# A change to a kernel

A Trainium2 kernel in Tile. Each change is traced through the code before it is run; then its result is given, and at the end why.

## The inputs

The reference program's inputs, by name, type and shape:

~~~text
x: float32 [1, 256, 512]
ctx_1024: float32 [1, 25088, 512]
L0_xattn_Wq: float32 [128, 512]
L0_xattn_bq: float32 [128]
L0_xattn_Wk: float32 [128, 512]
L0_xattn_bk: float32 [128]
L0_xattn_Wv: float32 [512, 512]
L0_xattn_bv: float32 [512]
L0_attn_W_kv_down: float32 [512, 128]
L0_attn_W_k_up: float32 [128, 512]
L0_attn_W_v_up: float32 [128, 512]
L0_attn_W_q: float32 [512, 512]
L0_attn_W_q_rope: float32 [512, 32]
L0_attn_W_k_rope: float32 [128, 32]
L0_attn_W_o: float32 [512, 512]
L0_ffn_gate_w: float32 [8, 512]
L0_ffn_wg: float32 [8, 512, 128]
L0_ffn_wu: float32 [8, 512, 128]
L0_ffn_wd: float32 [8, 128, 512]
~~~

## The kernel

This version passes the check below.

~~~python
import math
from contextlib import ExitStack
import numpy as np
import concourse.bass as bass
import concourse.tile as tile
from concourse import mybir
from concourse.masks import make_identity
from concourse._compat import with_exitstack
F32 = mybir.dt.float32
F32R = mybir.dt.float32r
BF16 = mybir.dt.bfloat16
AF = mybir.ActivationFunctionType
ALU = mybir.AluOpType
AX = mybir.AxisListType
PSUM = bass.MemoryType.PSUM
DRAM = bass.MemoryType.DRAM
P = 128
T = 256
D = 512
KD = D // P
NKEY = 25088
CK = 512
NCH = NKEY // CK
NT = CK // P
E = 8
NH = 16
LAG = 2
MASKED = -3.0e38
def in_order(tc):
    last = {}
    why = mybir.DependencyInfo(mybir.DependencyClass.NoSync, mybir.DependencyReason.DATA)
    for i in list(tc.nc.cur_bb.bb.instructions):
        if i.engine not in (mybir.EngineType.PE, mybir.EngineType.Activation, mybir.EngineType.DVE):
            continue
        if i.engine in last:
            tc.add_manual_dep(i, last[i.engine], why, reason="in_order")
        last[i.engine] = i.name
@with_exitstack
def body(ctx, tc, a, out, nch=NCH):
    nc = tc.nc
    mm = nc.tensor.matmul
    copy, vcopy, tt2 = nc.scalar.copy, nc.vector.tensor_copy, nc.vector.tensor_tensor
    sb = ctx.enter_context(tc.tile_pool(name="sb", bufs=1))
    psum = ctx.enter_context(tc.tile_pool(name="psum", bufs=1, space=PSUM))
    dram = ctx.enter_context(tc.tile_pool(name="dram", bufs=1, space=DRAM))
    def f(t):
        return t.bitcast(F32)
    def split(hi, lo, src):
        copy(hi, src)
        tt2(lo, src, f(hi), ALU.subtract)
    def mm3(ps, ahi, alo, bhi, blo, first, last):
        mm(ps, lhsT=ahi, rhs=bhi, start=first, stop=False)
        mm(ps, lhsT=ahi, rhs=blo, start=False, stop=False)
        mm(ps, lhsT=alo, rhs=bhi, start=False, stop=last)
    def pair(name, shape, tag=None, bufs=1):
        return [sb.tile(shape, F32R, tag=f"{tag or name}{i}", name=f"{name}_{i}", bufs=bufs) for i in range(2)]
    def bank(name):
        return psum.tile([P, D], F32, tag="b", name=name, bufs=6)
    def tmp(name):
        return sb.tile([P, D], F32, tag="tmp", name=name, bufs=2)
    def toks(t):
        return slice(t * P, (t + 1) * P)
    ident = sb.tile([P, P], F32, name="ident")
    make_identity(nc, ident)
    half = sb.tile([P, 1], F32, name="half")
    nc.gpsimd.memset(half, -0.5)
    ones = sb.tile([P, 1], F32, name="ones")
    nc.gpsimd.memset(ones, 1.0)
    x_sb = [sb.tile([P, D], F32, tag=f"x{t}", name=f"x_sb{t}") for t in range(2)]
    bq = sb.tile([P, 1], F32, name="bq")
    bk = sb.tile([P, 1], F32, name="bk")
    bv = sb.tile([P, D], F32, name="bv")
    rows = sb.tile([P, 2], F32, name="rows")
    zacc = sb.tile([P, 2, T], F32, name="zacc")
    nc.vector.memset(zacc, 0.0)
    wv = pair("wv", [P, KD * D], "wvo")
    plain = {"wkvd": D, "wqr": 4 * 64, "wkr": 64, "wku": D, "wvu": D, "wq2": KD * D, "gate": KD * E}
    pw = {n: sb.tile([P, w], F32, name=n) for n, w in plain.items()}
    trig = sb.tile([64, T], F32, name="trig")
    spill = {n: dram.tile([P, 2 * w], F32, name=f"sp_{n}") for n, w in (("wo", KD * D), ("gu", E * 2 * D), ("dn", E * D))}
    todo = [("wv", at, None, at) for at in range(0, KD * D, D)]
    todo += [("gu", at, 2 * D, at // (2 * D) * 4 * D + at % (2 * D)) for at in range(0, E * 2 * D, D)]
    todo += [("dn", at, D, 2 * at) for at in range(0, E * D, D)]
    todo += [("wo", at, KD * D, at) for at in range(0, KD * D, D)]
    mask = sb.tile([P, P], F32, name="mask")
    nc.gpsimd.memset(mask, 0.0)
    nc.gpsimd.affine_select(out=mask, in_=mask, compare_op=ALU.is_ge, fill=MASKED, base=0, pattern=[[-1, P]],
                            channel_multiplier=1)
    identr = sb.tile([P, P], F32R, name="identr")
    vcopy(identr, ident)
    iota8 = sb.tile([P, E], F32, name="iota8")
    nc.gpsimd.iota(iota8, pattern=[[1, E]], base=-E, channel_multiplier=0, allow_small_or_imprecise_dtypes=True)
    def layernorm(xn, x, tag):
        s6 = sb.tile([P, nc.vector.BN_STATS_DIM], F32, tag="s6", name=f"s6{tag}", bufs=2)
        mv = sb.tile([P, 2], F32, tag="mv", name=f"mv{tag}", bufs=2)
        rs = sb.tile([P, 1], F32, tag="rs", name=f"rs{tag}", bufs=2)
        nc.vector.bn_stats(s6, x)
        nc.vector.bn_aggr(mv, s6)
        nc.vector.tensor_scalar(rs, mv[:, 1:2], 1e-5, None, ALU.add)
        nc.gpsimd.tensor_tensor(rs, rs, half, ALU.pow)
        nc.vector.tensor_scalar(xn, x, mv[:, 0:1], rs, ALU.subtract, ALU.mult)
    def transposed(ps, src):
        for j in range(KD):
            nc.tensor.transpose(ps[:, toks(j)], src[:, toks(j)], ident)
        return ps.rearrange("p (j t) -> p j t", j=KD)
    rT, rN, sT, sN, kp, zz = {}, {}, {}, {}, {}, {}
    def load_T(c, cut=1):
        rT[c] = sb.tile([P, KD, CK], F32, tag="rT", name=f"rT{c}", bufs=2)
        for j in range(0, KD, KD // cut):
            s = slice(j, j + KD // cut)
            nc.sync.dma_start(rT[c][:, s, :], a["ctxT"][c, :, s, :])
    def load_N(c):
        rN[c] = sb.tile([P, NT, D], F32, tag="rN", name=f"rN{c}", bufs=2)
        nc.sync.dma_start(rN[c], a["ctxN"][c])
    def split_T(c, cut=1):
        sT[c] = [sb.tile([P, KD, CK], F32R, tag=f"T{i}", name=f"T{i}_{c}", bufs=2 - i) for i in range(2)]
        r = rT.pop(c)
        for j in range(0, KD, KD // cut):
            s = slice(j, j + KD // cut)
            split(sT[c][0][:, s, :], sT[c][1][:, s, :], r[:, s, :])
    def split_N(c):
        sN[c] = pair(f"N{c}", [P, NT, D], "N", 2)
        split(*sN[c], rN.pop(c))
    def kp_mm(c):
        th, tl = sT.pop(c)
        kp[c] = ps = bank(f"kp_ps{c}")
        for j in range(KD):
            mm3(ps, wk[0][:, toks(j)], wk[1][:, toks(j)], th[:, j, :], tl[:, j, :], j == 0, j == KD - 1)
    def kp_out(c):
        ps, kp[c] = kp[c], pair(f"kp{c}", [P, CK], "kp", 2)
        nc.scalar.activation(kp[c][0], ps, AF.Identity, bias=bk)
        nc.vector.scalar_tensor_tensor(kp[c][1], ps, bk, f(kp[c][0]), ALU.add, ALU.subtract)
    def scores(c, p):
        ps = bank(f"sc{c}_{p}").rearrange("p (i t) -> p i t", i=2)
        for i in range(2):
            t = toks(2 * p + i)
            mm3(ps[:, i, :], kp[c][0][:, t], kp[c][1][:, t], qp[0], qp[1], True, True)
        z = sb.tile([P, 2, T], F32, tag="z", name=f"z{c}_{p}", bufs=2)
        nc.scalar.activation(z, ps, AF.Sigmoid, scale=1.0 / math.sqrt(128.0))
        zz[c, p] = pair(f"z{c}_{p}", [P, 2, T], "z", 2 * LAG)
        tt2(zacc, zacc, z, ALU.add)
        split(*zz[c, p], z)
    def av(c, t, q):
        zh, zl = zz[c, t // 2]
        nh, nl = sN[c]
        mm3(acc[q], zh[:, t % 2, toks(q)], zl[:, t % 2, toks(q)], nh[:, t, :], nl[:, t, :],
            c == 0 and t == 0, c == nch - 1 and t == NT - 1)
    def prepare(n):
        for _ in range(min(n, len(todo))):
            name, at, apart, to = todo.pop(0)
            r = sb.tile([P, D], F32, tag="wr", name=f"r_{name}{at}", bufs=2)
            nc.sync.dma_start(r, a[name][:, at:at + D])
            if name == "wv":
                split(wv[0][:, at:at + D], wv[1][:, at:at + D], r)
                continue
            hl = pair(f"w_{name}{at}", [P, D], "w", 2)
            split(*hl, r)
            for i in range(2):
                nc.sync.dma_start(spill[name][:, to + i * apart:to + i * apart + D], f(hl[i]))
    def load_split(n, tag):
        r = sb.tile([P, D], F32, tag="wr", name=f"{n}_r", bufs=2)
        nc.sync.dma_start(r, a[n])
        return r, pair(n, [P, D], tag)
    for t in range(2):
        nc.sync.dma_start(x_sb[t], a["x"][:, t, :])
    wk_r, wk = load_split("wk", "wk")
    load_T(0, 4)
    wq_r, wq = load_split("wq", "at")
    nc.sync.dma_start(bq, a["bq"])
    nc.sync.dma_start(bk, a["bk"])
    load_N(0)
    load_T(1)
    load_N(1)
    nc.sync.dma_start(bv, a["bv"])
    acc = [psum.tile([P, D], F32, tag=f"acc{q}", name=f"acc{q}") for q in range(2)]
    xh, xl = pair("xa", [P, KD, T], "oh")
    xn = [tmp(f"xa{tt}") for tt in range(2)]
    for tt in range(2):
        layernorm(xn[tt], x_sb[tt], f"a{tt}")
    split(*wk, wk_r)
    split_T(0, 4)
    kp_mm(0)
    for tt in range(2):
        split(xh[:, :, toks(tt)], xl[:, :, toks(tt)], transposed(bank(f"xa_ps{tt}"), xn[tt]))
    split(*wq, wq_r)
    qp = pair("qp", [P, T])
    ps = bank("qp_ps")[:, :T]
    for j in range(KD):
        mm3(ps, wq[0][:, toks(j)], wq[1][:, toks(j)], xh[:, j, :], xl[:, j, :], j == 0, j == KD - 1)
    nc.scalar.activation(qp[0], ps, AF.Identity, bias=bq)
    nc.vector.scalar_tensor_tensor(qp[1], ps, bq, f(qp[0]), ALU.add, ALU.subtract)
    kp_out(0)
    split_N(0)
    scores(0, 0)
    scores(0, 1)
    split_T(1)
    per = -(-len(todo) // max(1, nch - 5))
    late = []
    for c in range(nch):
        nx = c + 1 < nch
        now = (0, 1) if c < nch - LAG else (0,)
        if c >= nch - LAG:
            late += [(c, t) for t in range(NT)]
        if c + 2 < nch:
            load_T(c + 2)
            load_N(c + 2)
        if nx:
            kp_mm(c + 1)
            split_N(c + 1)
            kp_out(c + 1)
        if c >= 2:
            prepare(per)
        if c + 2 < nch:
            split_T(c + 2)
        for t in range(NT):
            for q in now:
                av(c, t, q)
            if nx and t in (1, 2):
                scores(c + 1, t - 1)
        if c == 1:
            for n in plain:
                nc.sync.dma_start(pw[n], a[n])
            nc.sync.dma_start(trig, a["trig"])
    prepare(len(todo))
    zs = tmp("zs")[:, :T]
    tt2(zs, zacc[:, 0, :], zacc[:, 1, :], ALU.add)
    ps = bank("rows_ps")
    for tt in range(2):
        mm(ps[:, tt:tt + 1], lhsT=zs[:, toks(tt)], rhs=ones, start=True, stop=True)
    vcopy(rows, ps[:, 0:2])
    for tt in range(2):
        nc.vector.scalar_tensor_tensor(x_sb[tt], bv, rows[:, tt:tt + 1], x_sb[tt], ALU.mult, ALU.add)
    x1 = [sb.tile([P, D], F32, name=f"x1{t}") for t in range(2)]
    x2 = [None, None]
    xT = [sb.tile([P, KD, P], F32, tag=f"xT{t}", name=f"xT{t}") for t in range(2)]
    yT = [None, None]
    oh, ol = pair("o", [P, KD, T], "oh")
    xn = [None, None]
    kbd = [sb.tile([P, 2, 4, T], F32, tag="rT", name=f"kbd{i}", bufs=2) for i in range(2)]
    for i in range(2):
        nc.gpsimd.memset(kbd[i], 0.0)
    kr = sb.tile([32, T], F32, name="kr")
    rm = [pair(f"rm{tt}", [P, P * (tt + 1)]) for tt in range(2)]
    sums = sb.tile([P, 2, NH], F32, name="sums")
    gu, dn = [None] * E, [None] * E
    def load_gu(e, tag, bufs):
        gu[e] = sb.tile([P, 2, 2 * D], F32R, tag=tag, name=f"gu{e}", bufs=bufs)
        nc.sync.dma_start(f(gu[e]), spill["gu"][:, e * 4 * D:(e + 1) * 4 * D].rearrange("p (i w) -> p i w", i=2))
    def load_dn(e, tag, bufs):
        dn[e] = pair(f"dn{e}", [P, D], tag, bufs)
        for i in range(2):
            nc.sync.dma_start(f(dn[e][i]), spill["dn"][:, (2 * e + i) * D:(2 * e + i + 1) * D])
    for e, (tag, bufs) in enumerate((("T0", 2), ("T0", 2), ("T1", 1), ("rN", 2), ("rN", 2))):
        load_gu(e, tag, bufs)
    for e, tag in enumerate(("w", "w", "kp", "kp")):
        load_dn(e, tag, 2)
    def O1(tt):
        o = tmp(f"o{tt}")
        copy(o, acc[tt])
        return o
    def O2(tt, o):
        split(oh[:, :, toks(tt)], ol[:, :, toks(tt)], transposed(bank(f"o_ps{tt}"), o))
    def V(tt):
        ps = bank(f"v_ps{tt}")
        for j in range(KD):
            w = slice(j * D, (j + 1) * D)
            mm3(ps, oh[:, j, toks(tt)], ol[:, j, toks(tt)], wv[0][:, w], wv[1][:, w], j == 0, j == KD - 1)
        tt2(x1[tt], ps, x_sb[tt], ALU.add)
        xn[tt] = tmp(f"xb{tt}")
        layernorm(xn[tt], x1[tt], f"b{tt}")
    def X(tt):
        copy(xT[tt], transposed(bank(f"xb_ps{tt}"), xn[tt]))
    def prod(ps, tt, w):
        for j in range(KD):
            mm(ps, lhsT=w(j), rhs=xT[tt][:, j, :], start=j == 0, stop=j == KD - 1)
    def rotated(n, dst, ps, tt):
        c = sb.tile([32, P], F32, tag="rc", name=f"rc{n}{tt}")
        s = sb.tile([32, P], F32, tag="rsn", name=f"rsn{n}{tt}")
        tt2(c, ps[0:32], trig[0:32, toks(tt)], ALU.mult)
        tt2(s, ps[32:64], trig[32:64, toks(tt)], ALU.mult)
        tt2(dst, c, s, ALU.add)
    ckv, qr = [None] * 2, [None] * 2
    def CKV(tt):
        ps = bank(f"ckv_ps{tt}")[:, 0:P]
        prod(ps, tt, lambda j: pw["wkvd"][:, toks(j)])
        ckv[tt] = sb.tile([P, P], F32, name=f"ckv{tt}")
        copy(ckv[tt], ps)
    def QR(tt):
        ps = bank(f"qr_ps{tt}")[0:64, 0:P]
        prod(ps, tt, lambda j: pw["wqr"][:, 64 * j:64 * (j + 1)])
        qr[tt] = sb.tile([32, P], F32, name=f"qr{tt}")
        rotated("q", qr[tt], ps, tt)
    def KR(tt):
        ps = bank(f"kr_ps{tt}")[0:64, 0:P]
        mm(ps, lhsT=pw["wkr"], rhs=ckv[tt], start=True, stop=True)
        rotated("k", kr[:, toks(tt)], ps, tt)
    def K(tt):
        ps = bank(f"k_ps{tt}").rearrange("p (h g t) -> p h g t", h=2, g=2)
        for g in range(KD):
            mm(ps[:, g // 2, g % 2, :], lhsT=pw["wku"][:, toks(g)], rhs=ckv[tt], start=True, stop=True)
        for h in range(2):
            for j in range(4):
                r = slice(32 * j, 32 * j + 32)
                (copy if j % 2 else vcopy)(kbd[h][r, :, j, toks(tt)], ps[r, h])
    def VS(tt):
        ps = bank(f"vs_ps{tt}")
        mm(ps, lhsT=ckv[tt], rhs=pw["wvu"], start=True, stop=True)
        copy(vs[:, tt, :], ps)
    qps = [None, None]
    def Q(tt, g):
        if g == 0:
            qps[tt] = bank(f"q_ps{tt}").rearrange("p (g t) -> p g t", g=KD)
        prod(qps[tt][:, g, :], tt, lambda j: pw["wq2"][:, j * D + g * P:j * D + (g + 1) * P])
        if g % 2:
            copy(qs[:, tt, g - 1:g + 1, :], qps[tt][:, g - 1:g + 1, :])
    def RM(tt):
        nk = P * (tt + 1)
        ps = bank(f"rm_ps{tt}")[:, :nk]
        mm(ps, lhsT=qr[tt], rhs=kr[:, :nk], start=True, stop=True)
        r = tmp(f"rm{tt}")[:, :nk]
        tt2(r[:, tt * P:], ps[:, tt * P:], mask, ALU.add)
        if tt:
            vcopy(r[:, :P], ps[:, :P])
        split(*rm[tt], r)
    pv = [None, None]
    pr, pt = {}, {}
    def heads(tt, u):
        return (u, 0, 4) if tt == 0 else (u // 2, 2 * (u % 2), 2)
    def S(tt, u):
        g, h0, n = heads(tt, u)
        nk = P * (tt + 1)
        p3 = bank(f"s{tt}_{u}").rearrange("p (h k) -> p h k", h=n)
        mm(p3, lhsT=qs[:, tt, g, :], rhs=kbd[g // 2][:, g % 2, h0:h0 + n, :nk], start=True, stop=False)
        for i in range(2):
            mm(p3, lhsT=identr, rhs=rm[tt][i][:, None, :].broadcast_to([P, n, nk]), start=False, stop=i == 1)
        mx = sb.tile([P, 4], F32, tag="mx", name=f"mx{tt}_{u}", bufs=4)
        nc.vector.tensor_reduce(mx[:, :n], p3, AX.X, ALU.max)
        nc.vector.tensor_scalar(mx[:, :n], mx[:, :n], -0.125, None, ALU.mult)
        pr[tt, u] = sb.tile([P, D], F32, tag="wr", name=f"pr{tt}_{u}", bufs=2).rearrange("p (h k) -> p h k", h=n)
        for i in range(n):
            h = 4 * g + h0 + i
            nc.scalar.activation(pr[tt, u][:, i, :], p3[:, i, :], AF.Exp, bias=mx[:, i:i + 1], scale=0.125,
                                 accum_out=sums[:, tt, h:h + 1])
    def PT(tt, u):
        n = heads(tt, u)[2]
        ps = bank(f"pt{tt}_{u}")
        for i in range(n):
            for kt in range(tt + 1):
                nc.tensor.transpose(ps[:, toks(i * (tt + 1) + kt)], pr[tt, u][:, i, toks(kt)], ident)
        pt[tt, u] = sb.tile([P, D], F32, tag="z", name=f"pt{tt}_{u}", bufs=2)
        vcopy(pt[tt, u], ps)
    def PV(tt, u):
        g, h0, n = heads(tt, u)
        if u == 0:
            pv[tt] = psum.tile([P, KD, P], F32, tag=f"acc{tt}", name=f"pv{tt}")
        for i in range(n):
            r = slice(32 * (h0 + i), 32 * (h0 + i + 1))
            for kt in range(tt + 1):
                mm(pv[tt][r, g, :], lhsT=vs[:, kt, g * P + r.start:g * P + r.stop],
                   rhs=pt[tt, u][:, toks(i * (tt + 1) + kt)], start=kt == 0, stop=kt == tt)
    rT2, att = [None] * 2, [None] * 2
    def R(tt):
        r = sb.tile([P, NH], F32, tag="r", name=f"r{tt}")
        nc.vector.reciprocal(r, sums[:, tt, :])
        rx = tmp(f"rx{tt}")
        vcopy(rx.rearrange("p (h d) -> p h d", h=NH), r[:, :, None].broadcast_to([P, NH, 32]))
        ps = transposed(bank(f"r_ps{tt}"), rx)
        rT2[tt] = tmp(f"rT{tt}").rearrange("p (g t) -> p g t", g=KD)
        copy(rT2[tt], ps)
    def AT(tt):
        at = tmp(f"at{tt}").rearrange("p (g t) -> p g t", g=KD)
        tt2(at, pv[tt], rT2[tt], ALU.mult)
        att[tt] = [t.rearrange("p (g t) -> p g t", g=KD) for t in pair(f"at{tt}", [P, D], "at")]
        split(*att[tt], at)
    def WO(tt):
        ps = bank(f"wo_ps{tt}")
        for g in range(KD):
            w = slice(g * D, (g + 1) * D)
            mm3(ps, att[tt][0][:, g, :], att[tt][1][:, g, :], wo[0][:, w], wo[1][:, w], g == 0, g == KD - 1)
        x2[tt] = sb.tile([P, D], F32, tag=f"x{tt}", name=f"x2{tt}")
        tt2(x2[tt], ps, x1[tt], ALU.add)
        xn[tt] = tmp(f"xc{tt}")
        layernorm(xn[tt], x2[tt], f"c{tt}")
    def Y(tt):
        ps = transposed(bank(f"xc_ps{tt}"), xn[tt])
        split(yhl[0][:, :, toks(tt)], yhl[1][:, :, toks(tt)], ps)
        yT[tt] = sb.tile([P, KD, P], F32, tag=f"xT{tt}", name=f"yT{tt}")
        copy(yT[tt], ps)
    hot = [None, None]
    def LG(tt):
        ps = bank(f"lg_ps{tt}")[:, 0:E]
        for j in range(KD):
            mm(ps, lhsT=yT[tt][:, j, :], rhs=pw["gate"][:, j * E:(j + 1) * E], start=j == 0, stop=j == KD - 1)
        lg = sb.tile([P, E], F32, tag="lg", name=f"lg{tt}")
        m1 = sb.tile([P, 1], F32, tag="m1", name=f"m1{tt}")
        vcopy(lg, ps)
        nc.vector.tensor_reduce(m1, lg, AX.X, ALU.max)
        nc.vector.scalar_tensor_tensor(lg, lg, m1, iota8, ALU.is_ge, ALU.mult)
        nc.vector.tensor_reduce(m1, lg, AX.X, ALU.min)
        hot[tt] = sb.tile([P, E], F32, name=f"hot{tt}")
        nc.vector.tensor_scalar(hot[tt], iota8, m1, None, ALU.is_equal)
    fo = [None, None]
    gps, inter = {}, {}
    def GU(tt, e, i):
        if i == 0:
            gps[tt, e] = bank(f"gu{tt}_{e}").rearrange("p (e w) -> p e w", e=2)
        w = gu[e + i]
        for j in range(KD):
            s = slice(2 * j * P, 2 * (j + 1) * P)
            mm3(gps[tt, e][:, i, :], yhl[0][:, j, toks(tt)], yhl[1][:, j, toks(tt)], w[:, 0, s], w[:, 1, s],
                j == 0, j == KD - 1)
        if i == 0:
            return
        p4 = gps[tt, e].rearrange("p e (i d) -> p e i d", i=2)
        b = e // 2 % 2
        r, q = ft[:, 0, b], ft[:, 1, b]
        nc.scalar.activation(r, p4[:, :, 0, :], AF.Relu)
        nc.vector.scalar_tensor_tensor(q, p4[:, :, 0, :], 0.0, f(r), ALU.max, ALU.mult)
        for k in range(2):
            nc.vector.scalar_tensor_tensor(q[:, k, :], p4[:, k, 1, :], hot[tt][:, e + k:e + k + 1], f(q[:, k, :]),
                                           ALU.mult, ALU.mult)
    def IT(tt, e):
        b = e // 2 % 2
        ps = bank(f"it{tt}_{e}")[:, :2 * P].rearrange("p (e t) -> p e t", e=2)
        for k in range(2):
            nc.tensor.transpose(ps[:, k, :], f(ft[:, 1, b, k, :]), ident)
        split(ft[:, 2, b], ft[:, 3, b], ps)
    def DN(tt, e):
        b = e // 2 % 2
        if e == 0:
            fo[tt] = psum.tile([P, D], F32, tag=f"acc{tt}", name=f"fo{tt}")
        for k in range(2):
            mm3(fo[tt], ft[:, 2, b, k, :], ft[:, 3, b, k, :], dn[e + k][0], dn[e + k][1], e + k == 0, e + k == E - 1)
    def OUT(tt):
        y = tmp(f"y{tt}")
        tt2(y, fo[tt], x2[tt], ALU.add)
        nc.sync.dma_start(out[toks(tt), :], y)
    def AV1(n):
        for _ in range(min(n, len(late))):
            av(*late.pop(0), 1)
    o0 = O1(0)
    AV1(1)
    O2(0, o0)
    AV1(2)
    V(0)
    AV1(5)
    X(0)
    AV1(len(late))
    o1 = O1(1)
    t = sb.tile([P, 4 * D], F32, tag="N0", name="qvs", bufs=2)
    qs = t[:, :2 * D].rearrange("p (i g t) -> p i g t", i=2, g=KD)
    vs = t[:, 2 * D:].rearrange("p (i d) -> p i d", i=2)
    for e, tag in ((5, "N0"), (6, "N1"), (7, "N1")):
        load_gu(e, tag, 2)
    for e in range(4, E):
        load_dn(e, "z", 2 * LAG)
    CKV(0)
    O2(1, o1)
    QR(0)
    KR(0)
    K(0)
    V(1)
    wo = pair("wo", [P, KD * D], "wvo")
    for i in range(2):
        nc.sync.dma_start(f(wo[i]), spill["wo"][:, i * KD * D:(i + 1) * KD * D])
    RM(0)
    VS(0)
    for g in range(KD):
        Q(0, g)
    S(0, 0)
    X(1)
    S(0, 1)
    CKV(1)
    PT(0, 0)
    QR(1)
    S(0, 2)
    PV(0, 0)
    KR(1)
    K(1)
    PT(0, 1)
    VS(1)
    S(0, 3)
    PV(0, 1)
    Q(1, 0)
    PT(0, 2)
    Q(1, 1)
    PV(0, 2)
    RM(1)
    PT(0, 3)
    Q(1, 2)
    PV(0, 3)
    R(0)
    Q(1, 3)
    ft = sb.tile([P, 4 * D], F32R, tag="wq2", name="ft").rearrange("p (n b e d) -> p n b e d", n=4, b=2, e=2)
    yhl = pair("y", [P, KD, T], "oh")
    AT(0)
    fill = {1: lambda: WO(0), 4: lambda: (Y(0), LG(0))}
    S(1, 0)
    for u in range(8):
        if u < 7:
            S(1, u + 1)
        PT(1, u)
        if u in fill:
            fill[u]()
        if u:
            PV(1, u - 1)
    GU(0, 0, 0)
    PV(1, 7)
    R(1)
    GU(0, 0, 1)
    AT(1)
    GU(0, 2, 0)
    IT(0, 0)
    GU(0, 2, 1)
    WO(1)
    DN(0, 0)
    GU(0, 4, 0)
    IT(0, 2)
    GU(0, 4, 1)
    DN(0, 2)
    Y(1)
    GU(0, 6, 0)
    IT(0, 4)
    GU(0, 6, 1)
    LG(1)
    DN(0, 4)
    GU(1, 0, 0)
    IT(0, 6)
    GU(1, 0, 1)
    DN(0, 6)
    OUT(0)
    for e in range(2, E, 2):
        GU(1, e, 0)
        IT(1, e - 2)
        GU(1, e, 1)
        DN(1, e - 2)
    IT(1, E - 2)
    DN(1, E - 2)
    OUT(1)
    in_order(tc)
def _layout(i):
    g = {k: np.asarray(v) for k, v in i.items()}
    def kblk(w):
        k, n = w.shape
        return np.ascontiguousarray(w.reshape(k // P, P, n).transpose(1, 0, 2)).reshape(P, -1)
    ctx = g["ctx_1024"][0]
    r = {}
    r["x"] = g["x"][0].reshape(2, P, D).transpose(1, 0, 2)
    r["ctxN"] = ctx.reshape(NCH, NT, P, D).transpose(0, 2, 1, 3)
    r["ctxT"] = ctx.reshape(NCH, CK, KD, P).transpose(0, 3, 2, 1)
    r["wq"] = kblk(g["L0_xattn_Wq"].T)
    r["wk"] = kblk(g["L0_xattn_Wk"].T)
    r["bq"] = g["L0_xattn_bq"].reshape(P, 1)
    r["bk"] = g["L0_xattn_bk"].reshape(P, 1)
    r["wv"] = kblk(g["L0_xattn_Wv"].T)
    r["bv"] = np.broadcast_to(g["L0_xattn_bv"][None, :], (P, D))
    r["wkvd"] = kblk(g["L0_attn_W_kv_down"])
    r["wku"] = g["L0_attn_W_k_up"]
    r["wvu"] = g["L0_attn_W_v_up"]
    def rope(w):
        sw = np.concatenate([w[:, 16:], w[:, :16]], 1)
        return np.concatenate([w, sw], 1)
    r["wkr"] = kblk(rope(g["L0_attn_W_k_rope"]))
    r["wqr"] = kblk(rope(g["L0_attn_W_q_rope"]))
    r["wq2"] = kblk(g["L0_attn_W_q"])
    r["wo"] = kblk(g["L0_attn_W_o"])
    r["gate"] = kblk(g["L0_ffn_gate_w"].T)
    w = np.stack([g["L0_ffn_wg"], g["L0_ffn_wu"]], 2).reshape(E, KD, P, 2 * P)
    r["gu"] = w.transpose(2, 0, 1, 3).reshape(P, -1)
    r["dn"] = g["L0_ffn_wd"].transpose(1, 0, 2).reshape(P, -1)
    f = np.float32(1.0) / np.float32(10000.0) ** (np.arange(0, 32, 2, dtype=np.float32) / np.float32(32))
    ang = np.outer(np.arange(T, dtype=np.float32), f)
    c, s = np.cos(ang).T, np.sin(ang).T
    r["trig"] = np.concatenate([c, c, -s, s], 0).astype(np.float32)
    return {k: np.ascontiguousarray(v) for k, v in r.items()}
def kernel(**inputs):
    import concourse.bacc as bacc
    from concourse.bass_utils import run_bass_kernel_spmd
    arrays = _layout(inputs)
    nc = bacc.Bacc("TRN2", target_bir_lowering=False, num_devices=1)
    a = {n: nc.dram_tensor(f"in_{n}", v.shape, F32, kind="ExternalInput").ap() for n, v in arrays.items()}
    out = nc.dram_tensor("out_x", (T, D), F32, kind="ExternalOutput").ap()
    with tile.TileContext(nc) as tc:
        body(tc, a, out)
    res = run_bass_kernel_spmd(nc, [{f"in_{n}": v for n, v in arrays.items()}], core_ids=[0])
    return np.asarray(res.results[0]["out_x"]).reshape(1, T, D)
~~~

## The check

Each version is built for the chip and then run in the instruction-level simulator with its race detector on. The run must end, and the outputs must be finite and agree with the reference within bounds. A version can fail by a data race, a semaphore race, a deadlock, NaN or inf, wrong values, a read of memory that it has not written, or a refusal by the build. The simulator fills memory that was never written with NaN and refuses most reads of bytes that still belong to an earlier tile. Tile gives a tile its slot at its first write; tiles of one tag take their slots in the order in which the code first writes them, while other ready work may be reordered; a deadlock over slots is found when the kernel is built.

## Change 1, to the kernel above

~~~diff
--- before.py
+++ after.py
@@ -29,8 +29,9 @@
 def in_order(tc):
     last = {}
     why = mybir.DependencyInfo(mybir.DependencyClass.NoSync, mybir.DependencyReason.DATA)
+    engines = (mybir.EngineType.PE, mybir.EngineType.Activation, mybir.EngineType.DVE, mybir.EngineType.Pool)
     for i in list(tc.nc.cur_bb.bb.instructions):
-        if i.engine not in (mybir.EngineType.PE, mybir.EngineType.Activation, mybir.EngineType.DVE):
+        if i.engine not in engines:
             continue
         if i.engine in last:
             tc.add_manual_dep(i, last[i.engine], why, reason="in_order")
@@ -45,9 +46,9 @@
     dram = ctx.enter_context(tc.tile_pool(name="dram", bufs=1, space=DRAM))
     def f(t):
         return t.bitcast(F32)
-    def split(hi, lo, src):
+    def split(hi, lo, src, eng=nc.vector):
         copy(hi, src)
-        tt2(lo, src, f(hi), ALU.subtract)
+        eng.tensor_tensor(lo, src, f(hi), ALU.subtract)
     def mm3(ps, ahi, alo, bhi, blo, first, last):
         mm(ps, lhsT=ahi, rhs=bhi, start=first, stop=False)
         mm(ps, lhsT=ahi, rhs=blo, start=False, stop=False)
@@ -76,7 +77,8 @@
     wv = pair("wv", [P, KD * D], "wvo")
     plain = {"wkvd": D, "wqr": 4 * 64, "wkr": 64, "wku": D, "wvu": D, "wq2": KD * D, "gate": KD * E}
     pw = {n: sb.tile([P, w], F32, name=n) for n, w in plain.items()}
-    trig = sb.tile([64, T], F32, name="trig")
+    trig = pw["trig"] = sb.tile([64, T], F32, name="trig")
+    plain = list(pw)
     spill = {n: dram.tile([P, 2 * w], F32, name=f"sp_{n}") for n, w in (("wo", KD * D), ("gu", E * 2 * D), ("dn", E * D))}
     todo = [("wv", at, None, at) for at in range(0, KD * D, D)]
     todo += [("gu", at, 2 * D, at // (2 * D) * 4 * D + at % (2 * D)) for at in range(0, E * 2 * D, D)]
@@ -91,14 +93,17 @@
     iota8 = sb.tile([P, E], F32, name="iota8")
     nc.gpsimd.iota(iota8, pattern=[[1, E]], base=-E, channel_multiplier=0, allow_small_or_imprecise_dtypes=True)
     def layernorm(xn, x, tag):
-        s6 = sb.tile([P, nc.vector.BN_STATS_DIM], F32, tag="s6", name=f"s6{tag}", bufs=2)
-        mv = sb.tile([P, 2], F32, tag="mv", name=f"mv{tag}", bufs=2)
-        rs = sb.tile([P, 1], F32, tag="rs", name=f"rs{tag}", bufs=2)
-        nc.vector.bn_stats(s6, x)
-        nc.vector.bn_aggr(mv, s6)
-        nc.vector.tensor_scalar(rs, mv[:, 1:2], 1e-5, None, ALU.add)
-        nc.gpsimd.tensor_tensor(rs, rs, half, ALU.pow)
-        nc.vector.tensor_scalar(xn, x, mv[:, 0:1], rs, ALU.subtract, ALU.mult)
+        n = range(len(x))
+        s6 = [sb.tile([P, nc.vector.BN_STATS_DIM], F32, tag="s6", name=f"s6{tag}{i}", bufs=2) for i in n]
+        mv = [sb.tile([P, 2], F32, tag="mv", name=f"mv{tag}{i}", bufs=2) for i in n]
+        rs = [sb.tile([P, 1], F32, tag="rs", name=f"rs{tag}{i}", bufs=2) for i in n]
+        for i in n:
+            nc.vector.bn_stats(s6[i], x[i])
+            nc.vector.bn_aggr(mv[i], s6[i])
+            nc.vector.tensor_scalar(rs[i], mv[i][:, 1:2], 1e-5, None, ALU.add)
+            nc.gpsimd.tensor_tensor(rs[i], rs[i], half, ALU.pow)
+        for i in n:
+            nc.vector.tensor_scalar(xn[i], x[i], mv[i][:, 0:1], rs[i], ALU.subtract, ALU.mult)
     def transposed(ps, src):
         for j in range(KD):
             nc.tensor.transpose(ps[:, toks(j)], src[:, toks(j)], ident)
@@ -112,19 +117,22 @@
     def load_N(c):
         rN[c] = sb.tile([P, NT, D], F32, tag="rN", name=f"rN{c}", bufs=2)
         nc.sync.dma_start(rN[c], a["ctxN"][c])
-    def split_T(c, cut=1):
-        sT[c] = [sb.tile([P, KD, CK], F32R, tag=f"T{i}", name=f"T{i}_{c}", bufs=2 - i) for i in range(2)]
-        r = rT.pop(c)
-        for j in range(0, KD, KD // cut):
-            s = slice(j, j + KD // cut)
-            split(sT[c][0][:, s, :], sT[c][1][:, s, :], r[:, s, :])
-    def split_N(c):
-        sN[c] = pair(f"N{c}", [P, NT, D], "N", 2)
-        split(*sN[c], rN.pop(c))
-    def kp_mm(c):
-        th, tl = sT.pop(c)
-        kp[c] = ps = bank(f"kp_ps{c}")
-        for j in range(KD):
+    def split_T(c, blocks=(slice(0, KD),), eng=nc.vector):
+        if c not in sT:
+            sT[c] = [sb.tile([P, KD, CK], F32R, tag=f"T{i}", name=f"T{i}_{c}", bufs=2 - i) for i in range(2)]
+        for s in blocks:
+            split(sT[c][0][:, s, :], sT[c][1][:, s, :], rT[c][:, s, :], eng)
+    def split_N(c, blocks=(slice(0, NT),)):
+        if c not in sN:
+            sN[c] = pair(f"N{c}", [P, NT, D], "N", 2)
+        for s in blocks:
+            split(sN[c][0][:, s, :], sN[c][1][:, s, :], rN[c][:, s, :])
+    def kp_mm(c, blocks=range(KD)):
+        th, tl = sT[c]
+        if c not in kp:
+            kp[c] = bank(f"kp_ps{c}")
+        ps = kp[c]
+        for j in blocks:
             mm3(ps, wk[0][:, toks(j)], wk[1][:, toks(j)], th[:, j, :], tl[:, j, :], j == 0, j == KD - 1)
     def kp_out(c):
         ps, kp[c] = kp[c], pair(f"kp{c}", [P, CK], "kp", 2)
@@ -161,39 +169,47 @@
         r = sb.tile([P, D], F32, tag="wr", name=f"{n}_r", bufs=2)
         nc.sync.dma_start(r, a[n])
         return r, pair(n, [P, D], tag)
+    wk_r, wk = load_split("wk", "wk")
     for t in range(2):
         nc.sync.dma_start(x_sb[t], a["x"][:, t, :])
-    wk_r, wk = load_split("wk", "wk")
+    wq_r, wq = load_split("wq", "at")
     load_T(0, 4)
-    wq_r, wq = load_split("wq", "at")
     nc.sync.dma_start(bq, a["bq"])
     nc.sync.dma_start(bk, a["bk"])
+    load_T(1, 2)
     load_N(0)
-    load_T(1)
+    load_T(2)
     load_N(1)
     nc.sync.dma_start(bv, a["bv"])
     acc = [psum.tile([P, D], F32, tag=f"acc{q}", name=f"acc{q}") for q in range(2)]
     xh, xl = pair("xa", [P, KD, T], "oh")
     xn = [tmp(f"xa{tt}") for tt in range(2)]
-    for tt in range(2):
-        layernorm(xn[tt], x_sb[tt], f"a{tt}")
-    split(*wk, wk_r)
-    split_T(0, 4)
-    kp_mm(0)
-    for tt in range(2):
-        split(xh[:, :, toks(tt)], xl[:, :, toks(tt)], transposed(bank(f"xa_ps{tt}"), xn[tt]))
-    split(*wq, wq_r)
+    warm = sb.tile([P, 1], F32, name="warm")
+    nc.scalar.activation(warm, half, AF.Sigmoid)
+    split(*wk, wk_r, nc.gpsimd)
+    layernorm(xn, x_sb, "a")
+    split(*wq, wq_r, nc.gpsimd)
+    xps = [transposed(bank(f"xa_ps{tt}"), xn[tt]) for tt in range(2)]
+    for j in range(2):
+        split_T(0, [j])
+        split(xh[:, :, toks(j)], xl[:, :, toks(j)], xps[j])
+    split_T(0, [2, 3], nc.gpsimd)
+    kp_mm(0, [0, 1])
     qp = pair("qp", [P, T])
     ps = bank("qp_ps")[:, :T]
     for j in range(KD):
         mm3(ps, wq[0][:, toks(j)], wq[1][:, toks(j)], xh[:, j, :], xl[:, j, :], j == 0, j == KD - 1)
+    kp_mm(0, [2, 3])
     nc.scalar.activation(qp[0], ps, AF.Identity, bias=bq)
+    split_T(1, [0, 1])
     nc.vector.scalar_tensor_tensor(qp[1], ps, bq, f(qp[0]), ALU.add, ALU.subtract)
     kp_out(0)
-    split_N(0)
+    split_T(1, [2, 3])
+    kp_mm(1, [0, 1])
     scores(0, 0)
     scores(0, 1)
-    split_T(1)
+    split_N(0, range(NT))
+    kp_mm(1, [2, 3])
     per = -(-len(todo) // max(1, nch - 5))
     late = []
     for c in range(nch):
@@ -201,27 +217,31 @@
         now = (0, 1) if c < nch - LAG else (0,)
         if c >= nch - LAG:
             late += [(c, t) for t in range(NT)]
+        if c + 3 < nch:
+            load_T(c + 3)
         if c + 2 < nch:
-            load_T(c + 2)
             load_N(c + 2)
         if nx:
-            kp_mm(c + 1)
-            split_N(c + 1)
+            if c:
+                kp_mm(c + 1)
+                split_N(c + 1)
             kp_out(c + 1)
         if c >= 2:
             prepare(per)
         if c + 2 < nch:
             split_T(c + 2)
+        if not c:
+            split_N(1)
         for t in range(NT):
             for q in now:
                 av(c, t, q)
             if nx and t in (1, 2):
                 scores(c + 1, t - 1)
-        if c == 1:
-            for n in plain:
-                nc.sync.dma_start(pw[n], a[n])
-            nc.sync.dma_start(trig, a["trig"])
+        if c >= 4 and plain:
+            n = plain.pop()
+            nc.sync.dma_start(pw[n], a[n])
     prepare(len(todo))
+    nc.scalar.activation(warm, half, AF.Exp)
     zs = tmp("zs")[:, :T]
     tt2(zs, zacc[:, 0, :], zacc[:, 1, :], ALU.add)
     ps = bank("rows_ps")
@@ -265,9 +285,11 @@
         for j in range(KD):
             w = slice(j * D, (j + 1) * D)
             mm3(ps, oh[:, j, toks(tt)], ol[:, j, toks(tt)], wv[0][:, w], wv[1][:, w], j == 0, j == KD - 1)
+        return ps
+    def N1(tt, ps):
         tt2(x1[tt], ps, x_sb[tt], ALU.add)
         xn[tt] = tmp(f"xb{tt}")
-        layernorm(xn[tt], x1[tt], f"b{tt}")
+        layernorm([xn[tt]], [x1[tt]], f"b{tt}")
     def X(tt):
         copy(xT[tt], transposed(bank(f"xb_ps{tt}"), xn[tt]))
     def prod(ps, tt, w):
@@ -295,13 +317,13 @@
         mm(ps, lhsT=pw["wkr"], rhs=ckv[tt], start=True, stop=True)
         rotated("k", kr[:, toks(tt)], ps, tt)
     def K(tt):
-        ps = bank(f"k_ps{tt}").rearrange("p (h g t) -> p h g t", h=2, g=2)
-        for g in range(KD):
-            mm(ps[:, g // 2, g % 2, :], lhsT=pw["wku"][:, toks(g)], rhs=ckv[tt], start=True, stop=True)
         for h in range(2):
+            ps = bank(f"k_ps{tt}{h}")[:, :2 * P].rearrange("p (g t) -> p g t", g=2)
+            for g in range(2):
+                mm(ps[:, g, :], lhsT=pw["wku"][:, toks(2 * h + g)], rhs=ckv[tt], start=True, stop=True)
             for j in range(4):
                 r = slice(32 * j, 32 * j + 32)
-                (copy if j % 2 else vcopy)(kbd[h][r, :, j, toks(tt)], ps[r, h])
+                (vcopy if h else copy)(kbd[h][r, :, j, toks(tt)], ps[r])
     def VS(tt):
         ps = bank(f"vs_ps{tt}")
         mm(ps, lhsT=ckv[tt], rhs=pw["wvu"], start=True, stop=True)
@@ -311,8 +333,8 @@
         if g == 0:
             qps[tt] = bank(f"q_ps{tt}").rearrange("p (g t) -> p g t", g=KD)
         prod(qps[tt][:, g, :], tt, lambda j: pw["wq2"][:, j * D + g * P:j * D + (g + 1) * P])
-        if g % 2:
-            copy(qs[:, tt, g - 1:g + 1, :], qps[tt][:, g - 1:g + 1, :])
+        if g == KD - 1:
+            copy(qs[:, tt], qps[tt])
     def RM(tt):
         nk = P * (tt + 1)
         ps = bank(f"rm_ps{tt}")[:, :nk]
@@ -380,7 +402,7 @@
         x2[tt] = sb.tile([P, D], F32, tag=f"x{tt}", name=f"x2{tt}")
         tt2(x2[tt], ps, x1[tt], ALU.add)
         xn[tt] = tmp(f"xc{tt}")
-        layernorm(xn[tt], x2[tt], f"c{tt}")
+        layernorm([xn[tt]], [x2[tt]], f"c{tt}")
     def Y(tt):
         ps = transposed(bank(f"xc_ps{tt}"), xn[tt])
         split(yhl[0][:, :, toks(tt)], yhl[1][:, :, toks(tt)], ps)
@@ -425,11 +447,11 @@
         for k in range(2):
             nc.tensor.transpose(ps[:, k, :], f(ft[:, 1, b, k, :]), ident)
         split(ft[:, 2, b], ft[:, 3, b], ps)
-    def DN(tt, e):
+    def DN(tt, e, k=None):
         b = e // 2 % 2
-        if e == 0:
+        if fo[tt] is None:
             fo[tt] = psum.tile([P, D], F32, tag=f"acc{tt}", name=f"fo{tt}")
-        for k in range(2):
+        for k in (range(2) if k is None else (k,)):
             mm3(fo[tt], ft[:, 2, b, k, :], ft[:, 3, b, k, :], dn[e + k][0], dn[e + k][1], e + k == 0, e + k == E - 1)
     def OUT(tt):
         y = tmp(f"y{tt}")
@@ -442,7 +464,7 @@
     AV1(1)
     O2(0, o0)
     AV1(2)
-    V(0)
+    N1(0, V(0))
     AV1(5)
     X(0)
     AV1(len(late))
@@ -459,55 +481,62 @@
     QR(0)
     KR(0)
     K(0)
-    V(1)
+    VS(0)
+    v1 = V(1)
     wo = pair("wo", [P, KD * D], "wvo")
     for i in range(2):
         nc.sync.dma_start(f(wo[i]), spill["wo"][:, i * KD * D:(i + 1) * KD * D])
     RM(0)
-    VS(0)
+    N1(1, v1)
     for g in range(KD):
         Q(0, g)
+    X(1)
     S(0, 0)
-    X(1)
+    CKV(1)
     S(0, 1)
-    CKV(1)
+    QR(1)
     PT(0, 0)
-    QR(1)
     S(0, 2)
+    KR(1)
     PV(0, 0)
-    KR(1)
     K(1)
     PT(0, 1)
-    VS(1)
     S(0, 3)
     PV(0, 1)
+    VS(1)
+    PT(0, 2)
     Q(1, 0)
-    PT(0, 2)
-    Q(1, 1)
     PV(0, 2)
     RM(1)
+    Q(1, 1)
     PT(0, 3)
     Q(1, 2)
     PV(0, 3)
+    Q(1, 3)
     R(0)
-    Q(1, 3)
     ft = sb.tile([P, 4 * D], F32R, tag="wq2", name="ft").rearrange("p (n b e d) -> p n b e d", n=4, b=2, e=2)
     yhl = pair("y", [P, KD, T], "oh")
     AT(0)
-    fill = {1: lambda: WO(0), 4: lambda: (Y(0), LG(0))}
     S(1, 0)
+    S(1, 1)
     for u in range(8):
-        if u < 7:
-            S(1, u + 1)
+        if u < 6:
+            S(1, u + 2)
         PT(1, u)
-        if u in fill:
-            fill[u]()
+        if u == 1:
+            WO(0)
+        if u == 4:
+            Y(0)
+        if u == 6:
+            LG(0)
+        if u == 6:
+            GU(0, 0, 0)
+        if u == 7:
+            R(1)
         if u:
             PV(1, u - 1)
-    GU(0, 0, 0)
+    GU(0, 0, 1)
     PV(1, 7)
-    R(1)
-    GU(0, 0, 1)
     AT(1)
     GU(0, 2, 0)
     IT(0, 0)
@@ -533,8 +562,11 @@
         GU(1, e, 0)
         IT(1, e - 2)
         GU(1, e, 1)
-        DN(1, e - 2)
+        DN(1, e - 2, 0)
+        if e < E - 2:
+            DN(1, e - 2, 1)
     IT(1, E - 2)
+    DN(1, E - 4, 1)
     DN(1, E - 2)
     OUT(1)
     in_order(tc)
~~~

### Trace

1. The hunks in order.
   - `in_order` also chains Pool instructions.
   - `split` gains `eng`, an engine for the low part.
   - `trig` joins `pw`, and `plain` becomes a list of 8 names.
   - `layernorm` takes lists (tags s6, mv, rs, two slots each).
   - `split_T`, `split_N` and `kp_mm` take blocks, with no pops.
   - Prologue: new DMA order, `load_T(2)` early, a new tile `warm`, Pool splits, and `kp_mm(1)` before the loop.
   - Loop: `load_T(c + 3)`, `split_N(1)` inside c=0, and one plain load per trip from c=4.
   - `V` is cut into `V` and `N1`; `K` uses two banks; the Q copy is whole; `DN` takes k.
   - Tail order: S runs two ahead of PT, GU(0,0,0) and R(1) move into the loop, DN(1,4,1) is deferred.

2. Pool chain. Program order on Pool is constants, wk low, pow a0, pow a1, wq low, T1_0 blocks 2 and 3, kbd memsets, then the later pows. Does any wait for something that stands behind it? wk low needs the Act copy of `wk[0]`, which follows only `warm`. The pows need DVE statistics from x. The kbd memsets need rT47 and rT48 free, and `split_T(48)` ran at c=46. No edge points forward.

3. Are the Pool operands legal? `split(*wk, wk_r, nc.gpsimd)`, the wq one and `split_T(0, [2, 3], nc.gpsimd)` read and write SBUF only. The splits from PSUM (`xps[j]`, `transposed(...)`, `IT`) keep the vector default. The Trainium skill's GPSIMD page forbids PSUM on that engine, and none of these calls breaks that. The output is F32R; the Trainium skill does not say whether Pool may write it, so a small doubt remains. The high part still comes from Act.

4. Layernorm. For "a" the loop makes s6a0, s6a1 and the like, two slots per tag, both live. Each pow reads the `rs[i]` just written by DVE, and the final loop reads both. Single calls pass one-element lists. Closed.

5. rT, two slots. First writes go rT0, rT1, rT2. `load_T(2)` needs rT0's readers, which are in `split_T(0, ...)` later in the code but on Act, DVE and Pool. Do those need a DMA behind `load_T(2)`? They need rT0, wk, x and wq, all issued earlier; bq and bk also precede it. No cycle. At c=0, `load_T(3)` needs rT1, split in the prologue. At c=20, rT23 takes rT21's slot, split at c=19. The last is c=45 with rT48; c=46 splits it.

6. T1 has one slot. `split_T(1, [0, 1])` writes T1_1 and needs T1_0 released by `kp_mm(0, [2, 3])`, which the PE runs before it in code order. T1_2 at c=0 needs `kp_mm(1, [2, 3])`, also earlier. T0 has two slots and follows the same way.

7. `kp_mm` in parts. For c=0, blocks 0 and 1 open the bank with start at j=0; the qp group runs in another bank; blocks 2 and 3 use start False and stop at j=3. `if c not in kp` keeps the same bank. `kp_out(0)` follows all four. For c=1, `if c:` skips the second computation and `kp_out(1)` reads the bank. From c=1 on, `kp_mm(c+1)` is whole. Integer blocks give [P, 512] on both sides.

8. N and rN. `split_N(0, range(NT))` covers t=0..3 before `av(0, ...)`. `split_N(1)` runs at c=0 before c=1. `load_N(2)` at c=0 needs rN0, already split. `load_N(3)` at c=1 needs rN1, split at c=0. N2 at c=1 needs N0, last read by `av(0, 3, 1)`. Closed.

9. Plain loads. `plain.pop()` at c=4..11 loads trig, gate, wq2, wvu, wku, wkr, wqr, wkvd: 8 names in 8 trips of 45. First reads come in the tail. All written for nch=49.

10. Space. Growth is `warm`, 32 bytes after padding, but the total is near 208 KiB, so it is added up.
   - Small early tiles (ident 512, six of 32), x 4096, bv 2048, zacc 2048: 8896.
   - wvo 16384, plain weights 15744, trig 1024, mask/identr/iota8 1056, norm stats 192: 43296.
   - rT, rN, T0 49152, T1 8192, N 32768, kp 8192: 141600.
   - z 4096, z pairs 16384, wr 4096, w 8192, tmp 4096, wk 4096, at 4096, oh 8192: 194848.
   - qp 2048, x1 4096, xT 4096, kr 1024, rm 3072, sums 128, ckv/qr/rc/rsn 3072, mx 128, r/lg/m1/hot 192: 212704.

   The limit of about 208 KiB is 212992, so 288 bytes remain, less any builder constants. It fits on this count; the margin is thin.

11. tmp, two slots. In the tail first writes go zs, o0, xb0, o1, rm0, xb1, rm1, rx0, rT0, at0, xc0, rx1, rT1, at1, xc1, y0, y1. RM(0) now precedes N1(1): rm0 needs xb0, read by X(0); xb1 needs o1, read by O2(1). rx0 needs xb1, read by X(1). rT1 at u=7 needs xc0, read by Y(0) at u=4. at1 needs rx1, transposed in R(1). None waits ahead.

12. pr, two slots, with S two ahead. At u=0, `S(1, 2)` writes pr(1,2) on Act, while pr(1,0) is read by PT(1,0) later in the code. Is it a cycle? PE order is S(1,2) matmuls, then PT(1,0), and PT(1,0) needs only pr(1,0) and a free bank. Act waits for PE, and PE does not wait for that Act instruction. At u=5, pr(1,7) waits for PT(1,5) the same way. The mx tile for u=6 needs exps of S(1,2), which wait for PT(1,0), long issued.

13. Banks, six. From R(0): r0, s10, s11, s12, pt10, s13, pt11, wo0, s14, pt12, s15, pt13, s16, pt14, xc0, s17, pt15, pt16, lg0, gu0_0, pt17, r1, gu0_2. pt12 needs s12, whose exps wait for PT(1,0), earlier on PE. pt15 needs s15, which waits for PT(1,3). r1 needs s17, which waits for PT(1,5). gu0_2 needs pt15. In the prologue sc0_1 needs xa_ps0, split earlier. Every wait points back.

14. Values in the tail. K: `toks(2 * h + g)` puts the same columns in `ps[:, g, :]`, and `kbd[h][r, :, j, ...]` receives [32, 2, 128]. The second start in that bank clears bits, not data, by the PSUM page of the Trainium skill. Q copies all of `qps` after g=3, before S. VS(0) and VS(1) precede their PVs. R(1) at u=7 follows S(1,7) of u=5, so all `sums` exist. GU(0,0,0) at u=6 reads yhl from u=4, and `hot[0]` is made at u=6, before GU(0,0,1).

15. DN. For tt=1 the pieces are e=0..3, then DN(1,4,0), IT(1,6), DN(1,4,1), DN(1,6). IT(1,6) writes b=1 while DN(1,4,1) reads b=0. Start falls on e+k=0 only, stop on 7. `fo[tt] is None` makes one tile.

16. Weighing. No certain fault was found. The riskiest new access is pr(1,2) over pr(1,0), closed by PT(1,0) depending on nothing from S(1,2)'s exps. What remains is the thin SBUF margin and the F32R output on Pool, both matters of a build refusal. The forecast is a pass.

Verdict before the run: it passes the check (chance of passing: 86 in 100).

### Result

The version passed the check.

## Why change 1 passed

A near version read memory that it had not written, or went out of bounds:

~~~text
RuntimeError: Attempt to read data for psum tensor fo1_5322 (id: 223) accessed memory that's potentially conflicting with
  - fo1_5318 (line 449, id: 222)
~~~

From that version to this one (the hunks that bear on the fault; 7 others are left out):

~~~diff
--- before.py
+++ after.py
@@ -446,5 +450,5 @@
     def DN(tt, e, k=None):
         b = e // 2 % 2
-        if e == 0:
+        if fo[tt] is None:
             fo[tt] = psum.tile([P, D], F32, tag=f"acc{tt}", name=f"fo{tt}")
         for k in (range(2) if k is None else (k,)):
~~~

The place that could break most easily is the split down-projection for token block 1. In the trip e=2 the tail now calls `DN(1, e - 2, 0)` and then `DN(1, e - 2, 1)`, so two separate calls arrive with e=0. All sixteen expert terms of the two token blocks rest on one accumulator per block, opened by `start` only at `e + k == 0`. `if fo[tt] is None:` creates that accumulator once.

The near version had `if e == 0:`. Its second call made another `fo1` tile under tag `acc1`. That call runs only k=1, so its first matmul has `first` false and adds onto a tile that nothing had started. The message names the pair: a read for `fo1_5322` conflicts with `fo1_5318`. That the reader is this matmul is likely, since the message names no instruction. The rule, a refusal to read bytes still belonging to an earlier tile, comes from the check and the message.

Before change 1, `if e == 0:` was safe because a single call ran both values of k. `DN(0, 0)` still does. What the near version would compute on a chip is not run.

The trace in hindsight. The forecast was right. Step 15 decided it: it lists the pieces for block 1 and closes them with "`fo[tt] is None` makes one tile", the line the near version lacked. Step 16 ranked the pr slots as riskiest instead, and did not carry that line forward. The recount gives 212704 bytes against about 212,800, leaving about 100, and the bank and tmp orders hold. The pass settles two open doubts for the build and the simulator: the space fits, and Pool may write the F32R low parts. It does not settle the second for a chip.

To carry over. When a helper that creates its accumulator on a first-index test is split into several calls with that same index, check that the tile is created once and that the call holding `start` writes the tile that later calls add to.
